# A change to a kernel

A Trainium2 kernel in raw Bass. Each change is traced through the code before it is run; then its result is given, and at the end why.

## The inputs

From the reference program:

~~~python
kernel_name = 'mk_decoder_preln_d1_seqx_r4_3ad1a2'
~~~

The reference program's inputs, by name, type and shape:

~~~text
x: float32 [4, 1024, 256]
ctx_1024: float32 [4, 77, 256]
mask_BxSxS2_ik1: int32 [4, 1024, 77]
L0_attn_Wq: float32 [256, 256]
L0_attn_bq: float32 [256]
L0_attn_Wk: float32 [256, 64]
L0_attn_bk: float32 [64]
L0_attn_Wv: float32 [256, 64]
L0_attn_bv: float32 [64]
L0_attn_Wo: float32 [256, 256]
L0_attn_bo: float32 [256]
L0_xattn_Wq: float32 [16, 256, 64]
L0_xattn_Wk: float32 [16, 256, 64]
L0_xattn_Wv: float32 [16, 256, 64]
L0_xattn_Wo: float32 [1024, 256]
L0_ffn_ln_scale: float32 [256]
L0_ffn_ln_bias: float32 [256]
L0_ffn_gate_w: float32 [8, 256]
L0_ffn_Wg: float32 [8, 256, 512]
L0_ffn_Wu: float32 [8, 256, 512]
L0_ffn_Wd: float32 [8, 512, 256]
L0_ffn_sWg: float32 [256, 512]
L0_ffn_sWu: float32 [256, 512]
L0_ffn_sWd: float32 [512, 256]
~~~

## The kernel

This version passes the check below. Parts that the changes do not touch are left out, as marked.

~~~python
import math
import concourse.bass as bass
from concourse import mybir
from contextlib import ExitStack
F32 = mybir.dt.float32
F32R = mybir.dt.float32r
BF16 = mybir.dt.bfloat16
I32 = mybir.dt.int32
U32 = mybir.dt.uint32
ALU = mybir.AluOpType
ACT = mybir.ActivationFunctionType
AX = mybir.AxisListType
P = 128
D = 256
KD = D // P
B = 4
S = 1024
TB = S // P
NT = B * TB
PRODUCTS = [(0, 0), (0, 1), (1, 0)]
LN_EPS = 1e-5
QUAD = 4
# ... lines 23 to 28 left out
NE = 8
TOP = 2
NTM = TOP * B * S // P + NE - 1
# ... lines 32 to 36 left out
HALF = 512
# ... lines 38 to 44 left out
def at(i, per, plus):
    return i * per + plus
def peeled(i, below):
    return isinstance(i, int) and i < below
def staggered(eng, n, lags, step):
    depth = max(lags) + 1
    low = depth + 1 + (depth + 1) % 2
    for s in range(low):
        step(lambda lag, s=s: (s - lag, (s - lag) % 2) if 0 <= s - lag < n else None)
# ... lines 54 to 58 left out
        step(lambda lag, s=s: (s - lag, (s - lag) % 2) if 0 <= s - lag < n else None)
# ... lines 60 to 67 left out
        for part, at_row in ((0, 0), (1, HD), (0, 2 * HD)):
# ... lines 69 to 75 left out
    X, ident, VA, q_parts, k_parts = T["X"], T["ident"], T["VA"], T["q_parts"], T["k_parts"]
# ... lines 77 to 79 left out
        def sem(name):
            return ctx.enter_context(nc.semaphore(name))
# ... lines 82 to 93 left out
        part = sb("part", [P, 2, 2, 3, HALF], F32R)
        psT = ctx.enter_context(nc.psum_tensor("psT", [P, 2, HALF], F32))
# ... lines 96 to 114 left out
        stored = T["q_stored"]
# ... lines 116 to 153 left out
            def step(quad):
                if t := quad(0):
                    i, e = t
                    pool.wait_ge(veps_done, at(i, 1, 1))
                    pool.tensor_tensor(rstd[:, e, :], var_eps[:, e, :], neg_half[:, :], ALU.pow).then_inc(rstd_done, 1)
                    pool.wait_ge(rstd_done, at(i, 1, 1))
# ... lines 160 to 251 left out
                def turn(q):
                    if t := quad(1):
                        i, e = t
                        pe.wait_ge(xn_done, at(i, QUAD, q + 1))
                        if not peeled(i, 1) or q >= 2:
                            pe.wait_ge(xnT_done, at(i, QUAD, q - 1))
                        for k in range(KD):
                            tr = pe.transpose(psT[:, q % 2, k * P:(k + 1) * P], xn[:, e, q, k * P:(k + 1) * P], ident[:, :])
                        tr.then_inc(tr_done, 1)
# ... lines 261 to 299 left out
        def sem(name):
            return ctx.enter_context(nc.semaphore(name))
# ... lines 302 to 332 left out
        def bank_of(slot, m):
            return (slot * 2 * NU + m) % RING
# ... lines 335 to 341 left out
            def load(i, slot):
                if not (isinstance(i, int) and i < SLOTS):
                    sp.wait_ge(pv_done, count(i, NC, -NC * (SLOTS - 1)))
                load_group(sp, T, i, slot)
            def rows(i, slot, half):
                sp.wait_ge(mt_done, 2 * i + half + 1)
                sp.dma_start(m_parts[i, half, :].rearrange("(u k n) -> k u n", k=4, n=32), max_parts_t[:, :]).then_inc(m_stored, 16)
                sp.wait_ge(m_stored, 16 * (2 * i + half + 1))
                for r in range(2):
                    sp.dma_start(QS.bitcast(F32)[r * ROWS + KQ:r * ROWS + KM, slot, :, half * HALF:(half + 1) * HALF],
                                 m_parts[i, half, :].rearrange("(j a r n) -> r j a n", j=2, r=2, n=HALF)[r]).then_inc(rows_set[half], 16)
# ... lines 353 to 500 left out
EARLY_TILES = 24
# ... lines 502 to 513 left out
    offset = T["place"]["QS"] + 4608
    for name, shape in (("wo_sb", [P, KD, D]), ("bo_sb", [P, D]), ("OT", [P, 2, NKV, P])):
        T[name] = nc.alloc_sbuf_tensor_at(name, shape, F32, offset=offset)
# ... lines 517 to 525 left out
def phase_self_out(nc, T):
    X, ident = T["X"], T["ident"]
    with ExitStack() as ctx:
        def sb(name, shape, dt=F32):
            return ctx.enter_context(nc.sbuf_tensor(name, shape, dt))
        def sem(name):
            return ctx.enter_context(nc.semaphore(name))
# ... lines 533 to 538 left out
        psR = ctx.enter_context(nc.psum_tensor("psR", [P, 2, HALF], F32))
        psU = ctx.enter_context(nc.psum_tensor("psU", [P, 2, HALF], F32))
        psY = ctx.enter_context(nc.psum_tensor("psY", [P, 2, HALF], F32))
# ... lines 542 to 547 left out
        y_done = sem("so_y_done")
# ... lines 549 to 552 left out
            def load(i, e):
                sp.wait_ge(rows_done, at(i, 1, -1))
                load_rows(sp, T, i, e)
# ... lines 556 to 569 left out
            def step(tile):
                if t := tile(2):
                    i, e = t
                    pe.wait_ge(turned_in, at(i, 1, 1))
                    if not peeled(i, 2):
                        pe.wait_ge(x_added, at(i, 1, -1))
                    for k in range(KD):
                        mm = pe.matmul(psY[:, e, 0:D], ONT[:, e, k, :], wo[:, k, :], start=(k == 0), stop=(k == KD - 1))
                    mm.then_inc(y_done, 1)
                if t := tile(1):
                    i, e = t
                    pe.wait_ge(norm_done, at(i, 1, 1))
                    if not peeled(i, 2):
                        pe.wait_ge(turned_in, at(i, 1, -1))
                    for k in range(KD):
                        mm = pe.transpose(psU[:, e, k * P:(k + 1) * P], ON[:, e, k * P:(k + 1) * P], ident[:, :])
                    mm.then_inc(turned, 1)
                if t := tile(0):
                    i, e = t
                    pe.wait_ge(sums_in[e], at(i - e, 8, 16))
                    if not peeled(i, 2):
                        pe.wait_ge(norm_done, at(i, 1, -1))
                    for g in range(NKV):
                        mm = pe.transpose(psR[:, e, g * P:(g + 1) * P], OT[:, e, g, :], ident[:, :])
                    mm.then_inc(rows_done, 1)
# ... lines 595 to 597 left out
            def step(tile):
                if t := tile(0):
                    i, e = t
                    rows = psR[:, e, :].rearrange("p (h r) -> p h r", r=VW)
                    dve.wait_ge(rows_done, at(i, 1, 1))
                    if not peeled(i, 2):
                        dve.wait_ge(norm_done, at(i, 1, -1))
                        dve.wait_ge(turned, at(i, 1, -1))
                    dve.reciprocal(recip[:, e, :], rows[:, :, HD]).then_inc(recip_done, 1)
                    dve.wait_ge(recip_done, at(i, 1, 1))
                    dve.tensor_tensor(ON[:, e, :].rearrange("p (h d) -> p h d", d=HD), rows[:, :, 0:HD],
                                      recip[:, e, :].rearrange("p (h a) -> p h a", a=1).to_broadcast([P, NH, HD]),
                                      ALU.mult).then_inc(norm_done, 1)
                if t := tile(2):
                    i, e = t
                    dve.wait_ge(y_done, at(i, 1, 1))
                    dve.wait_ge(bias_added, at(i, 1, 1))
                    dve.tensor_tensor(X[:, i, :], psY[:, e, 0:D], X[:, i, :], ALU.add).then_inc(x_added, 1)
# ... lines 616 to 618 left out
            def copy(i, e):
                act.wait_ge(turned, at(i, 1, 1))
                if not peeled(i, 2):
                    act.wait_ge(y_done, at(i, 1, -1))
                act.activation(ONT[:, e, :, :], psU[:, e, 0:D].rearrange("p (k n) -> p k n", k=KD), ACT.Copy).then_inc(turned_in, 1)
# ... lines 624 to 630 left out
    offset = T["context_from"] = (nc.sbuf_usable_end - sum(4 * math.prod(shape[1:]) for shape in sizes.values())) // 32 * 32
    T["cx_products"] = nc.alloc_sbuf_tensor_at("cx_products", [P, B, KD, NPK * P], F32, offset=offset)
    for name, shape in sizes.items():
        T[name] = nc.alloc_sbuf_tensor_at(name, shape, F32, offset=offset)
# ... lines 635 to 643 left out
        part = (n - 1) % KD
        rows = T[w].rearrange("(k p) n -> p k n", p=P)
        size = rows.shape[1] // KD
        eng.dma_start(T[name][:, part * size:(part + 1) * size, :], rows[:, part * size:(part + 1) * size, :]).then_inc(T["cx_in"], 16)
def phase_context(nc, T):
    ident, VO, mx_kept, mx_in = T["ident"], T["VO"], T["mx_kept"], T["mx_in"]
    KX, cx, cxT, wk, wq, wv, wo, VX, VT = (T[f"cx_{n}"] for n in ("keys", "rows", "turned", "wk", "wq", "wv", "wo", "values", "products"))
    with ExitStack() as ctx:
        def sem(name):
            return ctx.enter_context(nc.semaphore(name))
# ... lines 654 to 687 left out
        def _(pe):
# ... lines 689 to 692 left out
            def by_heads(u, w, x, done):
                r, k = divmod(u % UNITS, KD)
                for h in range(2):
                    rows = slice(h * XD, (h + 1) * XD)
# ... lines 697 to 748 left out
        def _(dve):
            def low(u):
                r, k = divmod(u, KD)
                dve.wait_ge(high_in, u + 1)
                dve.tensor_tensor(pair_columns(MA[:, :, 1, k, :], r), pair_banks(u), pair_columns(MA[:, :, 0, k, :], r),
                                  ALU.subtract).then_inc(low_in, 1)
# ... lines 755 to 764 left out
            for n in range(1, BACK, 2):
                dve.wait_ge(r_done, n + 1)
                to, source = back(n)
                dve.tensor_copy(to, source).then_inc(r_in[1], 1)
        @block.scalar
        def _(act):
# ... lines 771 to 784 left out
            for n in range(0, BACK, 2):
                act.wait_ge(r_done, n + 1)
                to, source = back(n)
                act.activation(to, source, ACT.Copy).then_inc(r_in[0], 1)
def phase_cross(nc, T):
    X, XF, LG, ident, MX, VO = T["X"], T["XF"], T["LG"], T["ident"], T["MX"], T["VO"]
    mx_kept, mx_in = T["mx_kept"], T["mx_in"]
    with ExitStack() as ctx:
        def sb(name, shape, dt=F32):
            return ctx.enter_context(nc.sbuf_tensor(name, shape, dt))
        def sem(name):
            return ctx.enter_context(nc.semaphore(name))
# ... lines 797 to 822 left out
        psY = ctx.enter_context(nc.psum_tensor("psYx", [P, 1, HALF], F32))
# ... lines 824 to 853 left out
        y_done, y_in = sem("x_y_done"), sem("x_y_in")
# ... lines 855 to 860 left out
        def _(sp):
# ... lines 862 to 866 left out
            def load(i):
                if i >= 2:
                    sp.wait_ge(s_in, 3 * (i - 2) + 3)
                sp.dma_start(mask[:, i % 2, :], mk[i, :, :]).then_inc(mask_in[i % 2], 16)
# ... lines 871 to 891 left out
        def _(pool):
# ... lines 893 to 896 left out
            def step(tile):
# ... lines 898 to 909 left out
                if (t := tile(L_E)) and isinstance(t[0], int) and t[0] < len(T["shared_split"]):
                    n = t[0]
                    high, low = T["shared_split"][n]
# ... lines 913 to 923 left out
        def _(pe):
            def step(tile):
                def scores(banks):
                    if t := tile(L_S):
# ... lines 928 to 930 left out
                        for n in banks:
                            first, heads = SBANKS[n]
# ... lines 933 to 994 left out
        def _(dve):
# ... lines 996 to 1011 left out
            def add_eps(n, t):
                i, e = t
                _, _, source, source_done, out, done = norm(n, e)
                dve.wait_ge(source_done, at(i, 1, 1))
                dve.tensor_scalar(out, source[:, 1:2], LN_EPS, None, ALU.add).then_inc(done, 1)
            def step(tile):
# ... lines 1018 to 1100 left out
        def _(act):
            def step(tile):
# ... lines 1103 to 1144 left out
FI = 512
KF = FI // P
TOPK_EPS = 1e-5
EARLY_TILES = 24
LATE = NT - EARLY_TILES
END = EARLY_TILES + NTM
NALL = END + LATE
COPIES = 6
COUNT_AT = 3
HOT_AT = 7
HOT = 4
NHOT = NT // HOT
COLS = HOT * TOP
SPLIT_FROM = HOT_AT + NHOT + 1
PIECES = [1, 1, 2, 1, 2, 2, 2, 1]
def shared_places(nc, T):
    offset = (nc.sbuf_usable_end - 24 * 1024) // 32 * 32
    T["shared_from"] = offset
    T["shared_split"], T["shared_raw"] = [], []
    for name, shape in (("swg", [P, KD, FI]), ("swu", [P, KD, FI]), ("swd", [P, KF, D])):
        size = 4 * shape[1] * shape[2]
        high = nc.alloc_sbuf_tensor_at(f"{name}_high", shape, F32R, offset=offset)
        low = nc.alloc_sbuf_tensor_at(f"{name}_low", shape, F32R, offset=offset + size)
# ... lines 1168 to 1170 left out
def expert_places(nc, T):
    T["split"] = []
    for weight, tokens in (("WG", "X"), ("WU", "XF")):
        high, low = (nc.alloc_sbuf_tensor_at(f"m_{place}_split", [P, NE, KD, FI], F32R, offset=T["place"][place])
                     for place in (tokens, weight))
        T["split"].append((T[weight], high, low))
def phase_ffn(nc, T):
    ident, LG, WD, tile_expert, slots, tokens = (T[k] for k in ("ident", "LG", "WD", "tile_expert", "slots", "tokens"))
    xf_rows, acc = T["xf_rows"], T["acc"]
    out = T["out"].rearrange("b s d -> (b s) d")
    first = EARLY_TILES * P
    SPLIT, SHARED = T["split"], T["shared_split"]
    swd_kept_rows = T["swd_kept"]
    with ExitStack() as ctx:
        def sb(name, shape, dt=F32):
            return ctx.enter_context(nc.sbuf_tensor(name, shape, dt))
        def sem(name):
            return ctx.enter_context(nc.semaphore(name))
        def psum(name, banks):
            return ctx.enter_context(nc.psum_tensor(name, [P, banks, HALF], F32))
        place = [T["place"]["WD"]]
        def table(name, shape, dt=F32):
            t = nc.alloc_sbuf_tensor_at(name, shape, dt, offset=place[0])
            place[0] += -(-4 * math.prod(shape[1:]) // 32) * 32
# ... lines 1195 to 1200 stand in the diff
        assert nc.sbuf_base <= T["shared_from"]
        psG, psU, psT, psH, psY = psum("m_psG", 2), psum("m_psU", 2), psum("m_psT", 1), psum("m_psH", 1), psum("m_psY", 2)
        A3 = [P, NT, NE]
        top = table("r_top", [P, NT])
        ex = table("r_ex", A3)
# ... lines 1206 to 1214 left out
        before = table("r_before", [P, P])
        ones = table("r_ones", [P, P])
        sums = table("r_sums", [P, 2, NT, NE])
        counts = table("r_counts", [P, NE])
        counts_i = table("r_counts_i", [P, NE], I32)
# ... lines 1220 to 1225 stand in the diff
        slot_i = table("r_slot_i", [P, NT, TOP], I32)
        weight = table("r_weight", [P, NT, TOP])
        token = table("r_token", [P, NT, TOP])
        tile_no = table("r_tile_no", [P, NTM])
        row_no = table("r_row_no", [P, P])
        pad_row = table("r_pad_row", [P, 1])
        pad = table("r_pad", [P, NTM])
# ... lines 1233 to 1242 stand in the diff
        ht_done, ht_high, ht_in = sem("m_ht_done"), sem("m_ht_high"), sem("m_ht_in")
        y_done, y_in = sem("m_y_done"), sem("m_y_in")
        added = sem("m_added")
        acc_in = [sem("m_acc_even"), sem("m_acc_odd")]
        stored = [sem("m_stored_even"), sem("m_stored_odd")]
        copied = sem("m_copied")
# ... lines 1249 to 1258 left out
        w_in, wd_in = sem("m_w_in"), sem("m_wd_in")
        w_high, w_low = sem("m_w_high"), sem("m_w_low")
        wd_high, wd_low = sem("m_wd_high"), sem("m_wd_low")
        swd_kept, swd_in = sem("m_swd_kept"), sem("m_swd_in")
        NCONST = 7
        block = ctx.enter_context(nc.Block())
        def shared(i):
            return isinstance(i, int) and (i < EARLY_TILES or i >= END)
        def number(i):
            return i if i < EARLY_TILES else i - NTM
        def of_slots(i):
# ... lines 1270 to 1284 stand in the diff
            return ap[:, :].rearrange("p (a n) -> p a n", a=1).to_broadcast([P, COLS, n])
        @block.sync
        def _(sp):
# ... lines 1288 to 1345 stand in the diff
        @block.gpsimd
        def _(pool):
            pool.memset(ones[:, :], 1.0).then_inc(const, 1)
            pool.wait_ge(const, 1)
            pool.affine_select(out=before[:, :], in_=ones[:, :], compare_op=ALU.is_gt, fill=0.0,
# ... lines 1351 to 1362 left out
            def gather(i):
                pool.wait_ge(t_done, i - 1)
                pool.indirect_dma_start(out=xt[:, i % 2, :], out_offset=None, in_=xf_rows,
                                        in_offset=bass.IndirectOffsetOnAxis(ap=tokens[:, of_slots(i):of_slots(i) + 1], axis=0)).then_inc(gathered[i % 2], 16)
            def add(i):
                pool.wait_ge(y_in, i + 1)
                if of_slots(i):
                    pool.wait_ge(added, 16 * of_slots(i))
                pool.indirect_dma_start(out=acc, out_offset=bass.IndirectOffsetOnAxis(ap=tokens[:, of_slots(i):of_slots(i) + 1], axis=0),
                                        in_=yt[:, i % 2, :], in_offset=None, compute_op=ALU.add).then_inc(added, 16)
            for q in range(NHOT):
                e = q % 2
                pool.wait_ge(hot_done, 2 * q + 2)
                pool.tensor_tensor(hot_tile[:, e, :, 1, :], hot_tile[:, e, :, 0, :], columns(weight, q, NTM), ALU.mult).then_inc(tile_hot, 1)
                pool.wait_ge(tile_hot, 2 * q + 1)
                pool.tensor_tensor(hot_tile[:, e, :, 0, :], hot_tile[:, e, :, 0, :], columns(token, q, NTM), ALU.mult).then_inc(tile_hot, 1)
            pool.wait_ge(slots_done, 5)
            gather(EARLY_TILES)
            for i in range(EARLY_TILES, END + 2):
                if i + 1 < END:
                    gather(i + 1)
                if i == EARLY_TILES + 2:
                    for e in range(2):
                        pool.wait_ge(stored[e], 16 * (EARLY_TILES // 2))
                if i >= EARLY_TILES + 2:
                    add(i - 2)
            pool.wait_ge(added, 16 * NTM)
        @block.tensor
# ... lines 1391 to 1445 stand in the diff
                    for k in range(KF):
                        for a, b in PRODUCTS:
                            mm = pe.matmul(psY[:, e_bank, 0:D], HL[a][:, e, k, :], SHARED[2][b][:, k, :],
                                           start=(k == 0 and (a, b) == PRODUCTS[0]), stop=(k == KF - 1 and (a, b) == PRODUCTS[-1]))
                    mm.then_inc(y_done, 1)
            def beside(s):
                if s == COUNT_AT:
                    pe.wait_ge(const, 2)
                    pe.wait_ge(chosen_done, 1)
                    flat = both[:, :, :].rearrange("p t e -> p (t e)")
                    pe.matmul(ps[:, 0, :, :].rearrange("p t e -> p (t e)"), before[:, :], flat, start=True, stop=True)
                    pe.matmul(ps[:, 1, :, :].rearrange("p t e -> p (t e)"), ones[:, :], flat, start=True, stop=True).then_inc(counted, 1)
                q = s - HOT_AT - 1
                if 0 <= q < NHOT:
                    pe.wait_ge(hot_done, 2 * q + 2)
                    pe.wait_ge(tile_hot, 2 * q + 2)
                    for c in range(COLS):
# ... lines 1463 to 1469 stand in the diff
                return ap.rearrange("p (t a) -> p t a", a=1).to_broadcast(A3)
            def over_t(ap):
                return ap.rearrange("p (a e) -> p a e", a=1).to_broadcast(A3)
            def route():
                n = [0]
# ... lines 1475 to 1480 left out
                dve.tensor_tensor(ex[:, :, :], LG[:, :, :], over_e(top[:, :]), ALU.subtract).then_inc(max_off, 1)
# ... lines 1482 to 1495 left out
                dve.tensor_tensor(both[:, :, :], chosen[:, 0, :, :], chosen[:, 1, :, :], ALU.add).then_inc(chosen_done, 1)
# ... lines 1497 to 1536 left out
                dve.scalar_tensor_tensor(slot_row[:, :, :], slot_tile[:, :, :], -float(P), slot_of[:, :, :], ALU.mult, ALU.add).then_inc(slots_done, 1)
# ... lines 1538 to 1541 left out
                dve.tensor_copy(tile_expert[:, :], expert[:, :]).then_inc(slots_done, 1)
            def one_hot(q):
# ... lines 1544 to 1548 left out
                dve.tensor_tensor(hot_tile[:, q % 2, :, 0, :], numbers(tile_no, NTM), columns(slot_tile, q, NTM), ALU.is_equal).then_inc(hot_done, 1)
            def slots_learn():
                dve.wait_ge(inverted, NHOT)
                dve.tensor_scalar(pad[:, :], inverse[:, 0:NTM], 0.0, pad_row[:, 0:1], ALU.is_equal, ALU.mult).then_inc(slots_done, 1)
                dve.tensor_copy(slots[:, :], inverse[:, NTM:2 * NTM]).then_inc(slots_done, 1)
                dve.wait_ge(slots_done, 4)
# ... lines 1555 to 1585 stand in the diff
                            dve.wait_ge(added, at(i, 16, -16 * (EARLY_TILES + 1)))
                        dve.tensor_scalar(yt[:, e, :], psY[:, e, 0:D], slots[:, bass.ds(of_slots(i), 1)], None, ALU.mult).then_inc(y_in, 1)
                    if has_parts(i):
# ... lines 1589 to 1594 stand in the diff
                    next(chain, None)
                if 0 <= s - HOT_AT < NHOT:
                    one_hot(s - HOT_AT)
                if s == SPLIT_FROM:
# ... lines 1599 to 1629 stand in the diff
                        act.wait_ge(slots_done, 5)
                        act.wait_ge(wd_in, 16 * NE)
                        act.wait_ge(swd_kept, 32)
                    x = act.value_load(tile_expert[0:1, bass.ds(of_slots(i) + 1, 1)], min_val=0, max_val=NE - 1)
                    act.wait_ge(y_done, at(i, 1, 1))
                    act.activation(SHARED[2][0][:, :, :], WD[:, x, :, :], ACT.Copy).then_inc(wd_high, 1)
            def beside(s):
                if s == 0:
                    act.wait_ge(max_off, 1)
                    act.activation(ex[:, :, :], ex[:, :, :], ACT.Exp).then_inc(exp_done, 1)
                x = s - SPLIT_FROM
# ... lines 1641 to 1649 stand in the diff
            return nc.dram_tensor(name, shape, dt, kind="Internal").ap()
        T["place"] = {}
        def sb(stack, name, shape, dt=F32):
            T["place"][name] = -(-nc.sbuf_base // 32) * 32
            T[name] = stack.enter_context(nc.sbuf_tensor(name, shape, dt))
        T["q_parts"] = dram("q_parts", [B, 2, NKV, GH, HD, S], F32)
# ... lines 1656 to 1661 left out
        T["mx_in"] = ctx.enter_context(nc.semaphore("mx_in"))
# ... lines 1663 to 1665 left out
        sb(ctx, "ident", [P, P])
        with ExitStack() as attention:
# ... lines 1668 to 1671 left out
            with ExitStack() as stacks:
                sb(stacks, "QS", [P, SLOTS, GH // 2, S], F32R)
                sb(stacks, "KS", [P, SLOTS, S], F32R)
                T["q_stored"] = [stacks.enter_context(nc.semaphore(f"q_stored_{e}")) for e in ("even", "odd")]
# ... lines 1676 to 1696 left out
            sb(experts, "WD", [P, NE, KF, D])
            expert_places(nc, T)
            phase_ffn(nc, T)
def kernel(**inputs):
# ... lines 1701 to 1703 left out
    def rows(name):
        return np.ascontiguousarray(inputs[name])
# ... lines 1706 to 1728 left out
    T = {name: nc.dram_tensor(f"in_{name}", a.shape, mybir.dt.from_np(a.dtype), kind="ExternalInput").ap()
         for name, a in arrays.items()}
# ... lines 1731 to 1734 left out
~~~

## The check

Each version is built for the chip and then run in the instruction-level simulator with its race detector on. The run must end, and the outputs must be finite and agree with the reference within bounds. A version can fail by a data race, a semaphore race, a deadlock, NaN or inf, wrong values, a read of memory that it has not written, or a refusal by the build. The simulator fills memory that was never written with NaN and refuses most reads of bytes that still belong to an earlier tile.

## Change 1, to the kernel above

~~~diff
--- before.py
+++ after.py
@@ -1195,6 +1195,7 @@
             return t
         xt = sb("m_x", [P, 2, D])
         xT = [sb(f"m_xT{part}", [P, 2, KD, P], F32R) for part in range(2)]
+        turned_at = nc.sbuf_base - 4 * 2 * 2 * KD * P
         SG = sb("m_silu", [P, 2, FI])
         HL = [sb(f"m_hT{part}", [P, 2, KF, P], F32R) for part in range(2)]
         yt = sb("m_y", [P, 3, D])
@@ -1220,6 +1221,7 @@
         tiles = table("r_tiles", [P, NE])
         ends = table("r_ends", [P, 2, NE])
         slot = table("r_slot", A3)
+        routed = place[0]
         slot_of = table("r_slot_of", [P, NT, TOP])
         slot_tile = table("r_slot_tile", [P, NT, TOP])
         slot_row = table("r_slot_row", [P, NT, TOP])
@@ -1233,10 +1235,15 @@
         token_f = table("r_token_f", [P, NTM])
         expert = table("r_expert", [P, NTM])
         hot_row = table("r_hot_row", [P, 2, COLS, P])
-        hot_tile = table("r_hot_tile", [P, 2, COLS, 2, NTM])
-        assert place[0] <= T["place"]["WD"] + 4 * NE * KF * D
+        hot_tile = nc.alloc_sbuf_tensor_at("r_hot_tile", [P, 2, COLS, 2, NTM], F32, offset=T["place"]["WD"])
+        assert T["place"]["WD"] + 4 * 2 * COLS * 2 * NTM <= routed
+        last_wd = T["place"]["WD"] + 4 * (NE - 1) * KF * D
+        assert place[0] <= last_wd
+        xq = [nc.alloc_sbuf_tensor_at(f"m_xq{part}", [P, KD, HALF], F32R, offset=offset) for part, offset in enumerate((turned_at, last_wd))]
+        late_sum = nc.alloc_sbuf_tensor_at("m_late", [P, LATE, D], F32, offset=T["place"]["WD"])
         ps = psY[:, 1, :].rearrange("p (k t e) -> p k t e", k=2, e=NE)
         inverse = psY[:, 1, 0:2 * NTM]
+        first_in = sem("m_first_in")
         x_in, gathered = [sem("m_x_even"), sem("m_x_odd")], [sem("m_gathered_even"), sem("m_gathered_odd")]
         t_done, t_high, t_in = sem("m_t_done"), sem("m_t_high"), sem("m_t_in")
         g_done, u_done, silu_done, h_done = sem("m_g_done"), sem("m_u_done"), sem("m_silu_done"), sem("m_h_done")
@@ -1270,15 +1277,26 @@
             return i - EARLY_TILES
         def has_parts(i):
             return not isinstance(i, int) or EARLY_TILES <= i + 1 < END
-        def steps(step, eng, beside=lambda s: None):
-            for s in range(EARLY_TILES + 4):
-                step(lambda lag, s=s: (s - lag, (s - lag) % 2) if s >= lag else None)
-                beside(s)
+        QUADS = [QUAD * c for c in range(EARLY_TILES // QUAD)] + [END + QUAD * c for c in range(LATE // QUAD)]
+        assert EARLY_TILES % QUAD == 0 and LATE % QUAD == 0 and KF == QUAD
+        def bank_of(q):
+            return (psY if q < 2 else psH)[:, 0, q % 2 * D:(q % 2 + 1) * D]
+        def turned_bank(i, q):
+            return psG[:, (i - q) % 2, 0:D] if q % 2 else psT[:, 0, 0:D]
+        def of_quad(q):
+            return slice(q * P, (q + 1) * P)
+        def whole(ap):
+            return ap.rearrange("p k n -> p (k n)")
+        def experts(t):
+            return t if t and not shared(t[0]) else None
+        def steps(step, eng):
+            for s in range(EARLY_TILES + 1, EARLY_TILES + 4):
+                step(lambda lag, s=s: (s - lag, (s - lag) % 2))
             with eng.Fori(EARLY_TILES // 2 + 2, END // 2) as j:
                 for e in range(2):
                     step(lambda lag, j=j, e=e: (j * 2 + (e - lag), (e - lag) % 2))
-            for s in range(END // 2 * 2, NALL + 2):
-                step(lambda lag, s=s: (s - lag, (s - lag) % 2) if s - lag < NALL else None)
+            for s in range(END // 2 * 2, END + 2):
+                step(lambda lag, s=s: (s - lag, (s - lag) % 2))
         def columns(ap, q, n):
             return ap[:, q * HOT:(q + 1) * HOT, :].rearrange("p t (c a) -> p (t c) a", a=1).to_broadcast([P, COLS, n])
         def numbers(ap, n):
@@ -1288,58 +1306,76 @@
             def rows(n):
                 return slice(n * P, (n + 1) * P)
             def load(i):
-                if i >= 2:
+                if i >= QUAD:
                     sp.wait_ge(t_done, i - 1)
                 sp.dma_start(xt[:, i % 2, :], xf_rows[rows(number(i)), :]).then_inc(x_in[i % 2], 16)
             def load_sum(n):
                 if n >= 3:
                     sp.wait_ge(stored[(n - 3) % 2], 16 * ((n - 3) // 2 + 1))
                 sp.dma_start(yt[:, n % 3, :], acc[rows(n), :]).then_inc(acc_in[n % 2], 16)
-            def store(i, to):
-                n = number(i)
-                sp.wait_ge(y_in, i + 1)
+            def store(n):
+                sp.wait_ge(y_in, n + 1)
                 if n >= 2:
                     sp.wait_ge(stored[n % 2], 16 * (n // 2))
-                sp.dma_start(to[rows(n), :], yt[:, n % 3, :]).then_inc(stored[n % 2], 16)
-            load(0)
-            load(1)
+                sp.dma_start(acc[rows(n), :], yt[:, n % 3, :]).then_inc(stored[n % 2], 16)
+                if n + 3 < EARLY_TILES:
+                    load_sum(n + 3)
+            def load_last_weights(x):
+                sp.dma_start(WD[:, x, :, :], T["Wd"][x, :, :].rearrange("(k p) n -> p k n", p=P)).then_inc(wd_in, 16)
+            def copy(n):
+                piece = slice(n * (first // COPIES), (n + 1) * (first // COPIES))
+                sp.dma_start(out[piece, :].rearrange("(p r) d -> p (r d)", p=P),
+                             acc[piece, :].rearrange("(p r) d -> p (r d)", p=P)).then_inc(copied, 16)
+            for i in range(2):
+                load(i)
+            for i in range(2):
+                sp.dma_start(SG[:, i, 0:D], xf_rows[rows(2 + i), :]).then_inc(first_in, 16)
+            for n in range(3):
+                load_sum(n)
+            for i in range(QUAD, QUAD + 2):
+                load(i)
             for part in range(2):
                 sp.dma_start(swd_kept_rows[part, :, :, :], SHARED[2][part].bitcast(F32)[:, :, :]).then_inc(swd_kept, 16)
-            for s in range(EARLY_TILES + 2):
-                if s + 2 < EARLY_TILES:
-                    load(s + 2)
+            for s in range(EARLY_TILES):
+                c, j = divmod(s, QUAD)
+                if c and j == 0:
+                    for q in range(QUAD):
+                        store(s - QUAD + q)
                 if s < NE:
                     for name in ("Wg", "Wu"):
                         sp.dma_start(T[name.upper()][:, s, :, :], T[name][s, :, :].rearrange("(k p) n -> p k n", p=P)).then_inc(w_in, 16)
-                if 0 <= s - SPLIT_FROM < NE:
+                if 0 <= s - SPLIT_FROM < NE - 1:
                     if s == SPLIT_FROM:
                         sp.wait_ge(slots_done, 5)
-                    sp.dma_start(WD[:, s - SPLIT_FROM, :, :],
-                                 T["Wd"][s - SPLIT_FROM, :, :].rearrange("(k p) n -> p k n", p=P)).then_inc(wd_in, 16)
-                if s >= 2:
-                    store(s - 2, acc)
-                if s < EARLY_TILES:
-                    load_sum(s)
-            for i in range(END, END + 3):
+                    load_last_weights(s - SPLIT_FROM)
+                if j == QUAD - 1 and c + 1 < EARLY_TILES // QUAD:
+                    for i in range(s + 3, s + 7):
+                        if i < EARLY_TILES:
+                            load(i)
+            sp.wait_ge(u_done, EARLY_TILES)
+            load_last_weights(NE - 1)
+            for n in range(EARLY_TILES - QUAD, EARLY_TILES):
+                store(n)
+            for i in range(END, END + QUAD):
                 load(i)
             sp.wait_ge(swd_kept, 32)
             sp.wait_ge(y_done, END)
             for part in range(2):
                 sp.dma_start(SHARED[2][part].bitcast(F32)[:, :, :], swd_kept_rows[part, :, :, :]).then_inc(swd_in, 16)
-            load(END + 3)
+            for i in range(END + QUAD, END + QUAD + 2):
+                load(i)
+            sp.wait_ge(wd_low, NTM)
             sp.wait_ge(added, 16 * NTM)
-            load_sum(EARLY_TILES)
-            load_sum(EARLY_TILES + 1)
+            sp.dma_start(late_sum[:, :, :], acc[first:NT * P, :].rearrange("(t p) d -> p t d", p=P)).then_inc(acc_in[0], 16)
+            for n in range(COPIES):
+                copy(n)
             for i in range(END, NALL):
-                if i + 4 < NALL:
-                    load(i + 4)
-                store(i, out)
-                if i + 2 < NALL:
-                    load_sum(number(i + 2))
-                if i - END < COPIES:
-                    piece = slice((i - END) * (first // COPIES), (i - END + 1) * (first // COPIES))
-                    sp.dma_start(out[piece, :].rearrange("(p r) d -> p (r d)", p=P),
-                                 acc[piece, :].rearrange("(p r) d -> p (r d)", p=P)).then_inc(copied, 16)
+                if i == END:
+                    for ahead in range(END + QUAD + 2, NALL):
+                        load(ahead)
+                n = number(i)
+                sp.wait_ge(y_in, i + 1)
+                sp.dma_start(out[rows(n), :], late_sum[:, n - EARLY_TILES, :]).then_inc(stored[n % 2], 16)
             sp.wait_ge(copied, 16 * COPIES)
             for e in range(2):
                 sp.wait_ge(stored[e], 16 * (NT // 2))
@@ -1391,55 +1427,109 @@
         def _(pe):
             def expert_of(i):
                 return pe.value_load(tile_expert[0:1, bass.ds(of_slots(i), 1)], min_val=0, max_val=NE - 1)
+            def turn(to, rows):
+                for k in range(KD):
+                    mm = pe.transpose(to[:, k * P:(k + 1) * P], rows[:, k * P:(k + 1) * P], ident[:, :])
+                mm.then_inc(t_done, 1)
+            def turn_slots(i, e):
+                pe.wait_ge(gathered[e], at(i - e, 8, 16 - 8 * EARLY_TILES))
+                pe.wait_ge(t_in, at(i, 1, 0))
+                turn(psT[:, 0, 0:D], xt[:, e, :])
+            def turn_tokens(i, q):
+                if i >= 2:
+                    pe.wait_ge(t_in, i - 1)
+                if q == 1 and i >= QUAD:
+                    pe.wait_ge(silu_done, i - 2)
+                if 2 <= i < QUAD:
+                    pe.wait_ge(first_in, 32)
+                    turn(turned_bank(i, q), SG[:, i - 2, 0:D])
+                else:
+                    n = number(i)
+                    pe.wait_ge(x_in[i % 2], 16 * (n // 2 + (n < QUAD)))
+                    turn(turned_bank(i, q), xt[:, i % 2, :])
+            def hidden(i, j):
+                pe.wait_ge(t_in, i - j + QUAD)
+                for n, (bank, done, read) in enumerate(((psG, g_done, silu_done), (psU, u_done, h_done))):
+                    if i >= 2:
+                        pe.wait_ge(read, i - 1)
+                    for k in range(KD):
+                        for a, b in PRODUCTS:
+                            mm = pe.matmul(bank[:, i % 2, :], SHARED[n][b][:, k, j * P:(j + 1) * P], xq[a][:, k, :],
+                                           start=(k == 0 and (a, b) == PRODUCTS[0]), stop=(k == KD - 1 and (a, b) == PRODUCTS[-1]))
+                    mm.then_inc(done, 1)
+            def last(i, j, tiles):
+                if tiles[0] == 0:
+                    pe.wait_ge(ht_in, i + 1)
+                    if j == 0:
+                        if i:
+                            pe.wait_ge(y_in, i)
+                        if i == END:
+                            pe.wait_ge(swd_in, 32)
+                for q in tiles:
+                    for a, b in PRODUCTS:
+                        mm = pe.matmul(bank_of(q), whole(HL[a][:, i % 2, :, :])[:, of_quad(q)], SHARED[2][b][:, j, :],
+                                       start=(j == 0 and q % 2 == 0 and (a, b) == PRODUCTS[0]), stop=(j == KF - 1 and q % 2 == 1 and (a, b) == PRODUCTS[-1]))
+                if tiles[-1] == QUAD - 1:
+                    mm.then_inc(y_done, 1)
+            def turn_ahead(ahead, tiles):
+                for q in tiles:
+                    if ahead == EARLY_TILES and q == 0:
+                        turn_slots(ahead, 0)
+                    elif ahead != EARLY_TILES and ahead < NALL:
+                        turn_tokens(ahead + q, q)
+            def quad(i0, ahead):
+                for j in range(KF):
+                    i = i0 + j
+                    hidden(i, j)
+                    if j == KF - 1:
+                        turn_ahead(ahead, (0, 1))
+                    if j:
+                        last(i - 1, j - 1, range(QUAD))
+                    if j == KF - 1:
+                        last(i, j, range(1))
+                        turn_ahead(ahead, (2, 3))
+                        last(i, j, range(1, QUAD))
+                    beside(i)
             def step(tile):
-                if tile(1) and not shared(tile(1)[0]):
-                    if peeled(tile(1)[0], EARLY_TILES + 1):
+                if t := experts(tile(1)):
+                    if peeled(t[0], EARLY_TILES + 1):
                         pe.wait_ge(slots_done, 5)
-                    expert = expert_of(tile(1)[0])
-                if t := tile(2):
+                    expert = expert_of(t[0])
+                if t := experts(tile(2)):
                     i, e = t
                     pe.wait_ge(h_done, at(i, 1, 1))
-                    if not peeled(i, 1):
-                        pe.wait_ge(ht_in, at(i, 1, 0))
+                    pe.wait_ge(ht_in, at(i, 1, 0))
+                    if peeled(i, EARLY_TILES + 1):
+                        pe.wait_ge(y_in, EARLY_TILES)
                     for k in range(KF):
                         mm = pe.transpose(psH[:, 0, k * P:(k + 1) * P], SG[:, e, k * P:(k + 1) * P], ident[:, :])
                     mm.then_inc(ht_done, 1)
-                if t := tile(1):
+                if t := experts(tile(1)):
                     i, e = t
                     if isinstance(i, int) and i == EARLY_TILES:
                         pe.wait_ge(w_low, 2 * NE)
                     pe.wait_ge(t_in, at(i, 1, 1))
                     for n, (bank, done, read) in enumerate(((psG, g_done, silu_done), (psU, u_done, h_done))):
-                        if not peeled(i, 2):
-                            pe.wait_ge(read, at(i, 1, -1))
+                        pe.wait_ge(read, at(i, 1, -1))
                         for k in range(KD):
                             for a, b in PRODUCTS:
-                                w = SHARED[n][b][:, k, :] if shared(i) else SPLIT[n][1 + b][:, expert, k, :]
-                                mm = pe.matmul(bank[:, e, :], xT[a][:, e, k, :], w, start=(k == 0 and (a, b) == PRODUCTS[0]),
-                                               stop=(k == KD - 1 and (a, b) == PRODUCTS[-1]))
+                                mm = pe.matmul(bank[:, e, :], xT[a][:, e, k, :], SPLIT[n][1 + b][:, expert, k, :],
+                                               start=(k == 0 and (a, b) == PRODUCTS[0]), stop=(k == KD - 1 and (a, b) == PRODUCTS[-1]))
                         mm.then_inc(done, 1)
                 if t := tile(0):
                     i, e = t
-                    if shared(i):
-                        pe.wait_ge(x_in[e], 16 * (number(i) // 2 + 1))
+                    if experts(t):
+                        turn_slots(i, e)
                     else:
-                        pe.wait_ge(gathered[e], at(i - e, 8, 16 - 8 * EARLY_TILES))
-                    if not peeled(i, 1):
-                        pe.wait_ge(t_in, at(i, 1, 0))
-                    for k in range(KD):
-                        mm = pe.transpose(psT[:, 0, k * P:(k + 1) * P], xt[:, e, k * P:(k + 1) * P], ident[:, :])
-                    mm.then_inc(t_done, 1)
-                if t := tile(2):
-                    i, e = t
-                    if not shared(i):
-                        pe.wait_ge(wd_low, at(i, 1, 1 - EARLY_TILES))
-                    elif i == END:
-                        pe.wait_ge(swd_in, 32)
+                        for q in range(2 * (i - END), 2 * (i - END) + 2):
+                            turn_tokens(END + q, q)
+                if t := experts(tile(2)):
+                    i, e = t
+                    pe.wait_ge(wd_low, at(i, 1, 1 - EARLY_TILES))
                     pe.wait_ge(ht_in, at(i, 1, 1))
                     if peeled(i, EARLY_TILES + 1):
                         e_bank = 0
-                        if i:
-                            pe.wait_ge(y_in, i)
+                        pe.wait_ge(y_in, i)
                     else:
                         e_bank = e
                         pe.wait_ge(y_in, at(i, 1, -1))
@@ -1463,7 +1553,11 @@
                         mm = pe.matmul(inverse, hot_row[:, q % 2, c, :], hot_tile[:, q % 2, c, :, :].rearrange("p v n -> p (v n)"),
                                        start=(q == 0 and c == 0), stop=(q == NHOT - 1 and c == COLS - 1))
                     mm.then_inc(inverted, 1)
-            steps(step, pe, beside)
+            turn_ahead(0, range(QUAD))
+            for i0 in QUADS:
+                if i0 == END:
+                    steps(step, pe)
+                quad(i0, i0 + QUAD)
         @block.vector
         def _(dve):
             def over_e(ap):
@@ -1555,31 +1649,67 @@
                 dve.scalar_tensor_tensor(token_f[:, :], inverse[:, 0:NTM], float(NT * P), pad[:, :], ALU.add, ALU.add).then_inc(hot_done, 1)
                 dve.wait_ge(hot_done, 2 * NHOT + 1)
                 dve.tensor_copy(tokens[:, :], token_f[:, :]).then_inc(slots_done, 1)
+            def turned_slots(i, e):
+                dve.wait_ge(t_high, at(i, 1, 1))
+                dve.tensor_tensor(xT[1][:, e, :, :], psT[:, 0, 0:D].rearrange("p (k n) -> p k n", n=P), xT[0][:, e, :, :],
+                                  ALU.subtract).then_inc(t_in, 1)
+            def turned_tokens(i, q):
+                dve.wait_ge(t_high, i + 1)
+                dve.tensor_tensor(xq[1][:, :, of_quad(q)], turned_bank(i, q).rearrange("p (k n) -> p k n", n=P),
+                                  xq[0][:, :, of_quad(q)], ALU.subtract).then_inc(t_in, 1)
+            def gated(i, e):
+                dve.wait_ge(silu_done, at(i, 1, 1))
+                dve.wait_ge(u_done, at(i, 1, 1))
+                dve.tensor_tensor(SG[:, e, :], psU[:, e, :], SG[:, e, :], ALU.mult).then_inc(h_done, 1)
+            def low(i):
+                dve.wait_ge(ht_high, i + 1)
+                dve.tensor_tensor(whole(HL[1][:, i % 2, :, :]), SG[:, i % 2, :], whole(HL[0][:, i % 2, :, :]), ALU.subtract).then_inc(ht_in, 1)
+            def take_in(i0, tiles):
+                dve.wait_ge(y_done, i0 + QUAD)
+                for q in tiles:
+                    n = number(i0 + q)
+                    if i0 < EARLY_TILES:
+                        dve.wait_ge(acc_in[n % 2], 16 * (n // 2 + 1))
+                        to = yt[:, n % 3, :]
+                    else:
+                        dve.wait_ge(acc_in[0], 16 * (EARLY_TILES // 2 + 1))
+                        to = late_sum[:, n - EARLY_TILES, :]
+                    dve.tensor_tensor(to, bank_of(q), to, ALU.add).then_inc(y_in, 1)
+            def turned_ahead(ahead, tiles):
+                for q in tiles:
+                    if ahead == EARLY_TILES and q == 0:
+                        turned_slots(ahead, 0)
+                    elif ahead != EARLY_TILES and ahead < NALL:
+                        turned_tokens(ahead + q, q)
+            def quad(i0, before, ahead):
+                for j in range(KF):
+                    i = i0 + j
+                    if j == 0 and before is not None:
+                        take_in(before, range(QUAD - 1))
+                    gated(i, i % 2)
+                    if j == KF - 1:
+                        turned_ahead(ahead, (0, 1))
+                    low(i)
+                    if j == 0 and before is not None:
+                        take_in(before, range(QUAD - 1, QUAD))
+                    if j == KF - 1:
+                        turned_ahead(ahead, (2, 3))
+                    beside(i)
             def step(tile):
-                if t := tile(2):
+                if t := experts(tile(2)):
                     i, e = t
                     dve.wait_ge(ht_high, at(i, 1, 1))
                     dve.tensor_tensor(HL[1][:, e, :, :], psH[:, 0, :].rearrange("p (k n) -> p k n", n=P), HL[0][:, e, :, :],
                                       ALU.subtract).then_inc(ht_in, 1)
-                if t := tile(1):
-                    i, e = t
-                    dve.wait_ge(silu_done, at(i, 1, 1))
-                    dve.wait_ge(u_done, at(i, 1, 1))
-                    dve.tensor_tensor(SG[:, e, :], psU[:, e, :], SG[:, e, :], ALU.mult).then_inc(h_done, 1)
+                if t := experts(tile(1)):
+                    gated(*t)
                 if t := tile(0):
-                    i, e = t
-                    dve.wait_ge(t_high, at(i, 1, 1))
-                    dve.tensor_tensor(xT[1][:, e, :, :], psT[:, 0, 0:D].rearrange("p (k n) -> p k n", n=P), xT[0][:, e, :, :],
-                                      ALU.subtract).then_inc(t_in, 1)
+                    if experts(t):
+                        turned_slots(*t)
                 if t := tile(2):
                     i, e = t
-                    dve.wait_ge(y_done, at(i, 1, 1))
-                    if shared(i):
-                        n = number(i)
-                        bank = 0 if i < EARLY_TILES else e
-                        dve.wait_ge(acc_in[n % 2], 16 * (n // 2 + 1))
-                        dve.tensor_tensor(yt[:, n % 3, :], psY[:, bank, 0:D], yt[:, n % 3, :], ALU.add).then_inc(y_in, 1)
-                    else:
+                    if experts(t):
+                        dve.wait_ge(y_done, at(i, 1, 1))
                         if peeled(i, EARLY_TILES + 2):
                             dve.wait_ge(stored[(i - 3) % 2], 16 * ((i - 3) // 2 + 1))
                         else:
@@ -1589,6 +1719,10 @@
                         x = dve.value_load(tile_expert[0:1, bass.ds(of_slots(i) + 1, 1)], min_val=0, max_val=NE - 1)
                         dve.wait_ge(wd_high, at(i, 1, 2 - EARLY_TILES))
                         dve.tensor_tensor(SHARED[2][1][:, :, :], WD[:, x, :, :], SHARED[2][0][:, :, :], ALU.subtract).then_inc(wd_low, 1)
+                if (t := tile(0)) and not experts(t):
+                    dve.wait_ge(wd_low, NTM)
+                    for q in range(2 * (t[0] - END), 2 * (t[0] - END) + 2):
+                        turned_tokens(END + q, q)
             chain = route()
             def beside(s):
                 for _ in range(PIECES[s] if s < len(PIECES) else 0):
@@ -1599,31 +1733,71 @@
                     slots_learn()
                 x = s - SPLIT_FROM
                 if 0 <= x < NE:
-                    for m, (w, high, low) in enumerate(SPLIT):
+                    for m, (w, high, small) in enumerate(SPLIT):
                         dve.wait_ge(w_high, 2 * x + m + 1)
-                        dve.tensor_tensor(low[:, x, :, :], w[:, x, :, :], high[:, x, :, :], ALU.subtract).then_inc(w_low, 1)
-            steps(step, dve, beside)
+                        dve.tensor_tensor(small[:, x, :, :], w[:, x, :, :], high[:, x, :, :], ALU.subtract).then_inc(w_low, 1)
+            turned_ahead(0, range(QUAD))
+            for i0 in QUADS:
+                if i0 == END:
+                    take_in(EARLY_TILES - QUAD, range(QUAD))
+                    steps(step, dve)
+                quad(i0, i0 - QUAD if i0 not in (0, END) else None, i0 + QUAD)
+            take_in(NALL - QUAD, range(QUAD))
         @block.scalar
         def _(act):
+            def turned_slots(i, e):
+                act.wait_ge(t_done, at(i, 1, 1))
+                act.wait_ge(u_done, EARLY_TILES if peeled(i, EARLY_TILES + 1) else at(i, 1, -1))
+                act.activation(xT[0][:, e, :, :], psT[:, 0, 0:D].rearrange("p (k n) -> p k n", n=P), ACT.Copy).then_inc(t_high, 1)
+            def turned_tokens(i, q):
+                act.wait_ge(t_done, i + 1)
+                if i >= QUAD:
+                    act.wait_ge(u_done, i - q)
+                act.activation(xq[0][:, :, of_quad(q)], turned_bank(i, q).rearrange("p (k n) -> p k n", n=P),
+                               ACT.Copy).then_inc(t_high, 1)
+            def turned_ahead(ahead, tiles):
+                for q in tiles:
+                    if ahead == EARLY_TILES and q == 0:
+                        turned_slots(ahead, 0)
+                    elif ahead != EARLY_TILES and ahead < NALL:
+                        turned_tokens(ahead + q, q)
+            def quad(i0, ahead):
+                for j in range(KF):
+                    i = i0 + j
+                    act.wait_ge(g_done, i + 1)
+                    if i >= 2:
+                        act.wait_ge(ht_in, i - 1)
+                    act.activation(SG[:, i % 2, :], psG[:, i % 2, :], ACT.Silu).then_inc(silu_done, 1)
+                    if j == KF - 1:
+                        turned_ahead(ahead, (0, 1))
+                    act.wait_ge(h_done, i + 1)
+                    if i >= 2:
+                        act.wait_ge(y_done, i - 1)
+                    act.activation(whole(HL[0][:, i % 2, :, :]), SG[:, i % 2, :], ACT.Copy).then_inc(ht_high, 1)
+                    if j == KF - 1:
+                        turned_ahead(ahead, (2, 3))
+                    beside(i)
             def step(tile):
-                if t := tile(2):
-                    i, e = t
-                    act.wait_ge(ht_done, at(i, 1, 1))
-                    if not peeled(i, 2):
-                        act.wait_ge(y_done, at(i, 1, -1))
+                if t := experts(tile(2)):
+                    i, e = t
+                    act.wait_ge(ht_done, at(i, 1, 1 - EARLY_TILES))
+                    act.wait_ge(y_done, at(i, 1, -1))
                     act.activation(HL[0][:, e, :, :], psH[:, 0, :].rearrange("p (k n) -> p k n", n=P), ACT.Copy).then_inc(ht_high, 1)
-                if t := tile(1):
+                if t := experts(tile(1)):
                     i, e = t
                     act.wait_ge(g_done, at(i, 1, 1))
-                    if not peeled(i, 2):
-                        act.wait_ge(ht_done, at(i, 1, -1))
+                    if peeled(i, EARLY_TILES + 2):
+                        act.wait_ge(ht_in, i - 1)
+                    else:
+                        act.wait_ge(ht_done, at(i, 1, -1 - EARLY_TILES))
                     act.activation(SG[:, e, :], psG[:, e, :], ACT.Silu).then_inc(silu_done, 1)
                 if t := tile(0):
                     i, e = t
-                    act.wait_ge(t_done, at(i, 1, 1))
-                    if not peeled(i, 2):
-                        act.wait_ge(u_done, at(i, 1, -1))
-                    act.activation(xT[0][:, e, :, :], psT[:, 0, 0:D].rearrange("p (k n) -> p k n", n=P), ACT.Copy).then_inc(t_high, 1)
+                    if experts(t):
+                        turned_slots(i, e)
+                    else:
+                        for q in range(2 * (i - END), 2 * (i - END) + 2):
+                            turned_tokens(END + q, q)
                 if (t := tile(2)) and has_parts(t[0]):
                     i, e = t
                     if peeled(i, EARLY_TILES):
@@ -1641,9 +1815,13 @@
                 if 0 <= x < NE:
                     if x == 0:
                         act.wait_ge(w_in, 16 * 2 * NE)
-                    for w, high, low in SPLIT:
+                    for w, high, small in SPLIT:
                         act.activation(high[:, x, :, :], w[:, x, :, :], ACT.Copy).then_inc(w_high, 1)
-            steps(step, act, beside)
+            turned_ahead(0, range(QUAD))
+            for i0 in QUADS:
+                if i0 == END:
+                    steps(step, act)
+                quad(i0, i0 + QUAD)
 def decoder_layer(nc, T):
     with ExitStack() as ctx:
         def dram(name, shape, dt):
~~~

### Trace

1. The hunks in order.
- Tables: `turned_at`, `routed`, `last_wd`; `hot_tile` moves to the start of WD; `xq[0]` lies over `xT`, `xq[1]` over WD expert 7, `late_sum` over the WD start; semaphore `first_in`.
- Helpers: `QUADS`, `bank_of`, `turned_bank`, and `steps` cut to the expert tiles.
- Sync queue: loads, stores, `load_sum`, weight loads and output copies reordered.
- Tensor engine: shared tiles in quads over psG, psU, psT, psY bank 0 and psH.
- Vector engine: `take_in`, `turned_tokens`, `low`, and a quad order.
- Scalar engine: the same quads, with `ht_done` now counted from expert tiles.

2. Numbers. NTM = 8192/128 + 7 = 71, END = 95, NALL = 103, LATE = 8. `QUADS` is 0, 4, ..., 20, 95, 99. `steps` runs s = 25..27, then 28..93, then 94..96. Tile 24 is turned ahead by quad(20, 24). At s = 95 and 96 the engines turn tokens 95, 96 and 97, 98. Each tile is turned once, and `t_done` keeps one increment per tile.

3. Overlays. `xT` is two tensors of 4·2·2·128 = 2048 bytes, together 4096, and `xq[0]` is 4·2·512 = 4096. WD per expert is 4·4·256 = 4096, the size of `xq[1]`. Does expert 7's load hit `xq[1]` while it is read? `sp.wait_ge(u_done, EARLY_TILES)` stands before `load_last_weights(NE - 1)`, and tile 23's last up-projection matmul ends the reads. On the way back `dve.wait_ge(wd_low, NTM)` precedes tokens 95 on. `has_parts` holds for 23..93, which is 71 increments, so the count is reached. `late_sum` (8192 bytes) waits for the same count.

4. `hot_tile` takes 4·2·8·2·71 = 9088 bytes over the tables before `routed`. The last printed reads of `before` and `ones` come at s = 3, the first hot row at s = 7, after the last of `PIECES`. Several table lines and the head of `one_hot` are left out, so neither the assert nor the last reads of the tables can be fully settled here.

5. PSUM. `turned_bank(5, 1)` is psG bank 0; `pe.wait_ge(silu_done, i - 2)` = 3 covers tile 2's silu in that bank, and hidden(4) waits for `t_in` 8. At 96 the bank is 95 % 2 = 1; `silu_done` 94 covers tile 93, its last user. psT at 95 waits only for `t_in` 94, yet tile 94 reads psT up to 95. The same step issued tile 94's matmul first, behind `pe.wait_ge(t_in, at(i, 1, 1))` = 95, which closes it.

6. Output banks. q = 0 and 1 share psY bank 0. Only q = 0 at j = 0 carries `start`. By the Trainium skill's PSUM page it clears the bits of the whole bank, so q = 1's first matmul overwrites, and later ones add. The next quad's `last` waits `y_in` ≥ i = 4, all four reads of quad 0. The start of q = 0 is never repeated inside the quad.

7. `x_in` counts. Loads 0, 4, 6, ..., 22 give 11 on the even semaphore, and tile 96 makes 12; n = 25 asks 16·12. Tile 95 is the 12th on the odd one and n = 24 asks 16·12. Are two loads of one parity in flight? load(4) waits `t_done` 3, after the wait on load 0; load(5) waits 4, load(6) waits 5. Each is ordered behind its predecessor's consumer. `first_in` takes two loads, but its reader waits for the full 32.

8. `acc_in`. The new start is `for n in range(3): load_sum(n)`. In `load_sum` the only wait is `if n >= 3: sp.wait_ge(stored[(n - 3) % 2], ...)`, so n = 0, 1 and 2 go out with nothing between them. n = 0 increments `acc_in[0]` by 16, n = 1 increments `acc_in[1]`, and n = 2 increments `acc_in[0]` by 16 again. The buffers yt[0], yt[1], yt[2] are distinct, so the writes themselves do not clash.

9. Who waits on it? `take_in(0, range(3))` runs n = 0 first: `dve.wait_ge(acc_in[n % 2], 16 * (n // 2 + 1))`, which is `acc_in[0]` ≥ 16. Could an earlier wait cover both loads? `y_done` ≥ 4 depends on token loads, matmuls and activations; none waits on `acc_in`. The later queue instructions load(4) and load(5) wait on `t_done` only. So loads 0 and 2 are both open when the threshold 16 is tested.

10. Is queue order enough? The skill's DMA page says completion is not FIFO per issuing engine, and that two DMAs in flight sharing one semaphore let one fill the other's count. Sixteen may be reached by some engines of load 0 plus some of load 2. If nothing else orders load 0 before the test, `dve.tensor_tensor(to, bank_of(q), to, ALU.add)` can then read yt[0] before load 0 has landed.

11. Did the old order have this? It ran `store(s - 2, acc)` before `load_sum(s)`. At s = 2, store(0) waited `y_in` ≥ 1, which follows the vector engine's wait on `acc_in[0]` ≥ 16, so load 2 was issued after load 0 was consumed. The change removed that ordering. Later ones do not keep it either: load_sum(4) is issued after store(1)'s wait and waits for stored[1]; its issue follows `y_in` 2, but load 2 need not be consumed then. Load 2 and load 4 also share `acc_in[0]`, where n = 2 waits for 32. The sharing recurs.

12. Progress. At s = 3 the queue's load(9) waits `t_done` 8, met by quad 0's last turn from tiles 6 and 7 already loaded. `take_in` for n = 3 needs load_sum(3), issued at s = 4 after store(0), whose `y_in` 1 comes first. At s = 16 stores 12..15 precede the wait on `slots_done`, and their sums are taken before `slots_learn`. At the end, loads 101 and 102 wait for `t_done` 100 and 101, supplied by turns 99 and 100. No cycle appears.

13. The late stores share `stored` with several in flight, but the only wait after them is for the full 16·16, so no partial count is tested.

14. Weighing: the structural fault on every schedule is the shared `acc_in[0]` with loads 0 and 2 unordered against a wait for 16. The stale read of yt[0] is its consequence. The unseen table lines are a smaller risk. The forecast is a semaphore race at the first `take_in`.

Verdict before the run: it fails with a semaphore race (chance of passing: 10 in 100).

### Result

The version passed the check. It also gave the right result on a Trainium2 chip.

## Why change 1 passed

A near version failed with a data race:

~~~text
RaceCondition: Single-core race (core 0)
WRITE(m_xq1_15205) without proper synchronization with prior op READ(WD) which is DVE instruction #2616, but this WRITE is only synchronized with DVE instructions through #2613.
Prior Instruction I-18440 : DVE TensorTensor out=[dt.float32r@swd_low_12027_set:[[1024, 128], [1, 1024]]] in=[dt.float32@WD_set:R[DVE_tmp_18445][[8192, 128], [1, 1024]], dt.float32r@swd_high_12026_set:[[1024, 128], [1, 1024]]] op=AluOpType.subtract  update:S[m_wd_low]++1
[cut]
~~~

From that version to this one:

~~~diff
--- before.py
+++ after.py
@@ -1721,4 +1721,5 @@
                         dve.tensor_tensor(SHARED[2][1][:, :, :], WD[:, x, :, :], SHARED[2][0][:, :, :], ALU.subtract).then_inc(wd_low, 1)
                 if (t := tile(0)) and not experts(t):
+                    dve.wait_ge(wd_low, NTM)
                     for q in range(2 * (t[0] - END), 2 * (t[0] - END) + 2):
                         turned_tokens(END + q, q)
~~~

The tightest reuse is `xq[1]`, placed at `last_wd`, the bytes of WD's expert 7. In `steps` at s = 95, the vector engine first issues tile 93's low part, `tensor_tensor(SHARED[2][1][:, :, :], WD[:, x, :, :], ...).then_inc(wd_low, 1)`, then tile 95's `turned_tokens`, which writes `xq[1]`. x is a runtime value, so the read may cover expert 7.

`dve.wait_ge(wd_low, NTM)` orders the pair: tiles 23 to 93 give 71 increments, and NTM is 71. Each low part also waits for `wd_high`, which covers the scalar engine's WD reads. The near version lacks only this wait. Its message names DVE's WD read #2616 against the `m_xq1` write, synchronized only through #2613. The message supplies the rule: vector issue order alone does not order that write. The Trainium skill's VectorE page says that a read after a write on the same engine can need a semaphore; for this write after a read, the message is the evidence.

Loads 0 and 2 of `load_sum` do share `acc_in[0]` ahead of a wait for 16. The checker reported nothing. It accepts an increment that the wait did not count when that increment is ordered after the wait or after the increments counted; here it likely took both loads as landed already, since before `y_done` reaches 4 the tensor engine waits `x_in` for tokens 4 and 5, whose loads were issued behind loads 0 and 2 on the same queue. The skill's DMA page denies only that completion is FIFO per issuing engine; a pass does not contradict it, since it shows only that nothing was reported. The chip result was right; load 0 is issued long before `y_done` reaches 4, and the `x_in` waits for loads 4 and 5, behind it on the same queue, order it too.

The trace in hindsight. Step 14 went wrong. So did the last sentence of step 9: the tensor engine raises `y_done` to 4 only after its `x_in` waits for tokens 4 and 5, whose loads follow loads 0 and 2 on the same queue, so neither is open at the test. Step 8 holds: `for n in range(3): load_sum(n)` issues loads 0 and 2 before the wait for 16. Step 10 gave the DMA page's hardware statement as a possibility; step 14 took it to apply here and called the fault present "on every schedule". A partial count can mislead only if load 0 is still unfinished at `take_in`. `dve.wait_ge(y_done, i0 + QUAD)` puts that point after four tiles of matmuls, with load 0 issued before loads 4 and 5. The tensor engine waits for those two on the way to `y_done` 4, and by the DMA page their increments land after each engine's earlier writes, so the printed code orders load 0 before `take_in`. One queue is not by itself what makes two loads on one semaphore acceptable to the checker; here the wait for 16 comes after `y_done` 4, which already shows both landed, and the pass shows only that nothing was reported for this code.

Step 3 quoted `dve.wait_ge(wd_low, NTM)` and counted 71 correctly, but did not say that the preceding read is on the same engine, in the same step at s = 95. That adjacency made it the riskiest access. Step 14 ranked it nowhere.

To carry over. When a new buffer overlays one that the same engine has just read through a runtime index, check for a wait that covers that last read, or an explicit drain. When two loads from one queue share a semaphore, keep the hardware hazard apart from the forecast of what the checker reports.
